# Ternary gated feed-forward, rotary grouped-query causal attention, then feed-forward again

A Trainium2 kernel in raw Bass, and a series of changes to it. Each change is traced through the code, then its result is given.

The kernel runs a normalised gated feed-forward layer over 8 tiles of 512 tokens, then causal attention with rotary embedding over 16 batches, then the feed-forward layer again with the same ternary weights. The tensor engine forms products in eight PSUM banks, which the feed-forward and attention phases share under different names. The scalar engine computes Silu, the exponentials and the upper fp16 halves; the vector engine computes products, statistics and residuals; the GpSimd engine computes lower halves, rotary sums and normalisation. The sync engine issues the transposing DMAs, among them those for the normalised rows and the probabilities. Attention is a software pipeline in which a step handles several head pairs at different lags, and counting semaphores alone order the engines.

## The inputs

The reference program's inputs, by name, type and shape:

~~~text
L0_attn_x: float32 [16, 256, 256]
L0_attn_Wq: float32 [256, 2048]
L0_attn_Wk: float32 [256, 512]
L0_attn_Wv: float32 [256, 512]
L0_attn_Wo: float32 [2048, 256]
L0_attn_head_scale: float32 [1, 16, 1, 1]
L0_ffn_W_up: float32 [1024, 256]
L0_ffn_W_gate: float32 [1024, 256]
L0_ffn_W_down: float32 [256, 1024]
~~~

## The kernel

This version passes the check below. Parts that the changes do not touch are left out, as marked.

~~~python
from contextlib import ExitStack
import numpy as np
import concourse.bass as bass
from concourse import mybir
F32 = mybir.dt.float32
F16 = mybir.dt.float16
ALU = mybir.AluOpType
ACT = mybir.ActivationFunctionType
AX = mybir.AxisListType
BATCH, SEQ, D = 16, 256, 256
HEADS, KV, DH = 16, 4, 128
E = 1024
TOK = BATCH * SEQ
P = 128
DC = D // P
FC = E // P
TILE = 512
TILES = TOK // TILE
SUB = TILE // P
PAIRS = HEADS // 2
STEPS = BATCH * PAIRS
EPS = 1e-5
LNS = 16.0
WTOP = 1024.0
WMIN = 1e-12
QS = 2.0 ** -7
VS = 2.0 ** -8
PS = 2.0 ** 12
HSC = 2.0 ** -5
MASKED = -1e36
def program(nc, x, wq, wk, wv, wo, hscale, wu, wg, wd, cos_t, sin_t, out):
    ctx = ExitStack()
    with ctx:
        def sb(name, shape, dt):
            return ctx.enter_context(nc.sbuf_tensor(name, shape, dt))
        def pb(name):
            return ctx.enter_context(nc.psum_tensor(name, [P, 512], F32))
        def sem(name):
            return ctx.enter_context(nc.semaphore(name))
        X = sb("X", [P, TOK // P * D], F32)
        XX = sb("XX", [P, BATCH * 2 * DC * SEQ], F16)
        XXB = XX[:, :].rearrange("p (b m) -> p b m", b=BATCH)
        NHL = sb("NHL", [P, 2, 2, 512], F16)
        NHL2 = sb("NHL2", [P, 2, 512], F16)
        TU = sb("TU", [P, DC, E], F16)
        TG = sb("TG", [P, DC, E], F16)
        TD = sb("TD", [P, FC, D], F16)
        WQH, WQL = (sb(n, [P, DC, HEADS * DH], F16) for n in ("WQH", "WQL"))
        WKH, WKL = (sb(n, [P, DC, KV * DH], F16) for n in ("WKH", "WKL"))
        WVH, WVL = (sb(n, [P, DC, KV * DH], F16) for n in ("WVH", "WVL"))
        WOH, WOL = (sb(n, [P, HEADS, D], F16) for n in ("WOH", "WOL"))
        ARENA = sb("ARENA", [P, 8192], F32)
        RQ, RO = ARENA[:, 0:4096], ARENA[:, 4096:8192]
        OH = ARENA[:, 0:2048].bitcast(F16)
        OL = ARENA[:, 2048:4096].bitcast(F16)
        XN7 = ARENA[:, 4096:5120].rearrange("p (t c s d) -> p t c s d", t=2, c=DC, s=2)
        IDF = sb("IDF", [P, P], F32)
        ONES = sb("ONES", [P, P], F32)
        MASK = sb("MASK", [P, 2 * P], F32)
        SCR = sb("SCR", [P, 9216], F32)
        RU, RG, RD = X[:, 4096:6144], X[:, 6144:8192], SCR[:, 4096:6144]
        RK, RV = SCR[:, 7168:8192], SCR[:, 8192:9216]
        def pieces(lo, hi, dt, b):
            a = SCR[:, lo:hi]
            return (a.bitcast(dt) if dt is not F32 else a).rearrange("p (b n) -> p b n", b=b)
        SG, H32 = pieces(0, 1024, F32, 2), pieces(1024, 2048, F32, 2)
        HH, HL = pieces(2048, 3072, F16, 4), pieces(3072, 4096, F16, 4)
        XN = SCR[:, 6144:7168].rearrange("p (t c s d) -> p t c s d", t=2, c=DC, s=2)
        M1, M2 = pieces(0, 1024, F32, 2), pieces(1024, 2048, F32, 2)
        QF, KF = pieces(3072, 4096, F32, 2), pieces(4096, 5120, F32, 2)
        VH, VL = (ARENA[:, lo:lo + 512].bitcast(F16).rearrange("p (g n) -> p g n", g=2) for lo in (6656, 7168))
        EX = SCR[:, 5632:7168].rearrange("p (b n) -> p b n", b=2)
        PR = ARENA[:, 5120:6656].bitcast(F16).rearrange("p (b n) -> p b n", b=2)
        PT = SCR[:, 7168:8704].bitcast(F16).rearrange("p (b k n) -> p b k n", b=2, k=12)
        XN2 = SCR[:, 8704:9216].rearrange("p (c s d) -> p c s d", c=DC, s=2)
        COS = sb("COS", [P, 256], F32)
        SIN = sb("SIN", [P, 256], F32)
        ST = sb("ST", [P, 4, 6], F32)
        MV = sb("MV", [P, 4, 2], F32)
        VE = sb("VE", [P, 4], F32)
        RSTD = sb("RSTD", [P, 4], F32)
        NB = sb("NB", [P, 4], F32)
        NEGHALF = sb("NEGHALF", [P, 4], F32)
        WARM = sb("WARM", [P, 2], F32)
        HS = sb("HS", [P, HEADS], F32)
        PSUMS = sb("PSUMS", [P, 4], F32)
        FSC = sb("FSC", [P, 4], F32)
        FHALF = sb("FHALF", [P, 4], F32)
        FNEG = sb("FNEG", [P, 4], F32)
        FREC = sb("FREC", [P, 4], F32)
        SU16 = sb("SU16", [P, 1], F32)
        CS = sb("CS", [P, 1], F32)
        CY0 = sb("CY0", [P, 1], F32)
        CY = sb("CY", [P, 1], F32)
        PMAX = sb("PMAX", [P, 16], F32)
        PM4 = sb("PM4", [P, P], F32)
        AMC = sb("AMC", [P, 1], F32)
        AMD = sb("AMD", [P, 4], F32)
        AMG = sb("AMG", [P, 4], F32)
        AREC = sb("AREC", [P, 4], F32)
        AFAC = sb("AFAC", [P, 4], F32)
        SCQ0 = sb("SCQ0", [P, 1], F32)
        SCQ = sb("SCQ", [P, 1], F32)
        CW0 = sb("CW0", [P, 1], F32)
        CW = sb("CW", [P, 1], F32)
        NM = sb("NM", [P, 2, 4], F32)
        RS = sb("RS", [P, 2, 4], F32)
        RI = sb("RI", [P, 2, 4], F32)
        bank = [pb(f"bank{i}") for i in range(8)]
        UB, GB, YB, TB = bank[0:2], bank[2:4], bank[4:6], bank[6:8]
        FTOT = [YB[i % 2][:, 0:1] for i in range(3)]
        AMAX = TB[1][:, 0:4]
        PJ, SBK, OB, WB, RB = bank[0:2], bank[2:4], (bank[4], bank[6]), bank[5], bank[7]
# ... lines 114 to 132 left out
        half_done, out_done = sem("last_sums_half_done"), sem("out_done")
        proj, swap, mul, add, v_hi, v_lo = (
            sem(n) for n in ("proj_done", "rope_swapped", "rope_mul", "rope_add", "v_hi", "v_lo"))
        s_done, mx, ex, rcp, pn = (
            sem(n) for n in ("scores_done", "max_done", "exp_done", "recip_done", "probs_normed"))
        pt_t = [sem(f"probs_turned{i}") for i in range(2)]
        p_hi, p_lo, o_done, oh, ol = (
            sem(n) for n in ("probs_hi", "probs_lo", "o_done", "o_hi", "o_lo"))
        w_done, x2, a_st, a_mv, a_ve, a_rs, a_xn, a_hi, a_lo, a_x = (
            sem("at_" + n) for n in ("wo_done", "x2", "stats", "meanvar", "vareps", "rstd", "xn", "hi", "lo", "turned"))
        xv = x.rearrange("b (t p) d -> p (b t) d", p=P)
        ov = out.rearrange("b (t p) d -> p (b t) d", p=P)
        XV = X[:, :].rearrange("p (j d) -> p j d", d=D)
        def wait(eng, s, value):
            if not isinstance(value, int) or value > 0:
                eng.wait_ge(s, value)
        def wait_alone(eng, s, value):
            if not isinstance(value, int):
                value = eng.to_reg(value)
                eng.wait_ge(consts, 5)
            eng.wait_ge(s, value)
        BLOCKS = ((0, 128), (128, 384))
        flat = lambda a: a[:, :, :].rearrange("p c n -> p (c n)")
        CUTS = [(RQ, WQH, WQL, 1024, 0), (RK, WKH, WKL, 256, 1), (RV, WVH, WVL, 256, 2), (RO, WOH, WOL, 1024, 3)]
        CUT0 = 4
        LAG = 3
        TERNARY = {-1: [(0, 0), (1, 0)], 0: [(0, 1), (1, 1), (0, 2)], 1: [(2, 0)], 2: [(2, 1), (1, 2)], 4: [(0, 3), (1, 3)],
                   5: [(2, 2)], 7: [(2, 3)]}
        ORDER = [q for f in TERNARY for q in TERNARY[f]]
        MAXIMA = {9: [(1, 0)], 13: [(0, 1)], 15: [(0, 0)], 18: [(2, 0), (3, 0)], 20: [(0, 2)], 21: [(3, 3)], 22: [(0, 3), (3, 1)],
                  29: [(3, 2)]}
        def quarter(i, q):
            raw, t = ((RU, TU), (RG, TG), (RD, TD))[i]
            if i < 2:
                cut = lambda a: a[:, :, q * 256:(q + 1) * 256]
                return cut(raw.rearrange("p (c e) -> p c e", c=DC)), cut(t)
            return raw[:, q * 512:(q + 1) * 512], flat(t)[:, q * 512:(q + 1) * 512]
        def real(b, i, lag):
            return not isinstance(b, int) or 0 <= PAIRS * b + i - lag < STEPS
        NORMS = {}
        def norm_job(q, tile, stats, bias, center, hi, lo):
            for work, piece in (("stats", stats), ("bias", bias), ("center", center), ("hi", hi), ("lo", lo)):
                NORMS.setdefault((work, piece), []).append((q, tile))
        norm_job(1, 1, -1, 1, 2, 3, 3)
        for n in range(1, TILES):
            at = FC * n
            if n < TILES - 1:
                norm_job(2 * n, n + 1, at, at + 2, at + 3, at + 3, at + 3)
                norm_job(2 * n + 1, n - 1, at + 4, at + 6, at + 7, at + 9, at + 9)
            else:
                norm_job(2 * n, n - 1, at + 3, at + 5, at + 6, at + 6, at + 7)
        def norms(work, n, f):
            return NORMS.get((work, FC * n + f), ())
        def turned_ahead(q):
            return (q + 1) % 2, q // 2
        def ends(b):
            return None if isinstance(b, int) and not 0 <= b - 2 < BATCH else b - 2
        def x_tile(n, part, c):
            return XXB[:, bass.ds(2 * n, 2), part * 512 + c * SEQ:part * 512 + (c + 1) * SEQ]
        def x_rows(b, part, c, lo=0, size=SEQ):
            return XX[:, bass.ds(b * 1024 + (part * 512 + c * SEQ + lo), size)]
        def batches(eng, body):
            body(0)
            body(1)
            with eng.Fori(2, BATCH) as b:
                body(b)
            body(BATCH)
        def for_tiles(eng, body):
            body(0)
            with eng.Fori(1, TILES) as n:
                body(n)
        block = ctx.enter_context(nc.Block())
        @block.sync
        def _(sp):
# ... lines 207 to 225 left out
            def turn_rows(e):
                if isinstance(e, int):
                    sp.wait_ge(a_lo, e + 1)
                else:
                    ready = sp.to_reg(e + 1)
                    sp.wait_ge(consts, 5)
                    sp.wait_ge(a_lo, ready)
                sp.dma_start_transpose(XX[:, bass.ds(e * 1024, 1024)].rearrange("p (k n) -> p k n", n=P),
                                       NHL2[:, :, :].rearrange("p m n -> p (m n)")).then_inc(a_x, 16)
            turn_norm(1, 1, 1)
            sp.wait_ge(tern[0], 4)
# ... lines 237 to 242 left out
            def turn_probs(par):
                sp.dma_start_transpose(PT[:, par, :, :], PR[:, par, :]).then_inc(pt_t[par], 16)
            def batch(b):
                for i in range(PAIRS):
# ... lines 247 to 257 left out
                    if isinstance(b, int) and (b, i) == (0, 3):
                        turn_norm(2 * TILES - 1, TILES - 1, 1)
                    if i == 2 and ends(b) is not None:
                        turn_rows(ends(b))
            batches(sp, batch)
            turn_rows(BATCH - 1)
            with sp.Fori(0, TILES - 1) as n:
                sp.wait_ge(ff[1]["x_done"], n * SUB + SUB)
# ... lines 266 to 272 left out
        def _(gp):
# ... lines 274 to 284 left out
            def rstd(q):
                wait(gp, ln_xn, 4 * q)
                wait_alone(gp, ln_mv, 4 * q + 4)
                gp.tensor_scalar(VE[:, :], MV[:, :, 1], 1.0 / LNS ** 2, EPS / LNS ** 2, ALU.mult, ALU.add).then_inc(ln_ve, 1)
                gp.wait_ge(ln_ve, q + 1)
                gp.tensor_tensor(RSTD[:, :], VE[:, :], NEGHALF[:, :], ALU.pow).then_inc(ln_rs, 1)
            def ffn(layer, n):
                s = ff[layer]
                for f in range(FC):
                    gp.wait_ge(s["hh_done"], FC * n + f + 1)
                    gp.tensor_tensor(HL[:, f % 4, :], H32[:, f % 2, :], HH[:, f % 4, :], ALU.subtract).then_inc(s["hl_done"], 1)
                    if layer == 0:
                        for q, _ in norms("stats", n, f):
                            rstd(q)
                    if layer == 1 and isinstance(n, int) and n == 0 and f == 0:
                        rows_rstd(BATCH - 1)
            def rope_add(r, m, dst, scored):
                wait(gp, s_done, scored)
                gp.wait_ge(mul, r + 1)
                gp.tensor_tensor(dst, M1[:, m, :], M2[:, m, :], ALU.add).then_inc(add, 1)
            def rows_rstd(e):
                wait_alone(gp, a_mv, 2 * e + 2)
                gp.tensor_scalar(VE[:, 0:2], MV[:, 0:2, 1], 1.0 / LNS ** 2, EPS / LNS ** 2, ALU.mult, ALU.add).then_inc(a_ve, 1)
                gp.wait_ge(a_ve, e + 1)
                gp.tensor_tensor(RSTD[:, 0:2], VE[:, 0:2], NEGHALF[:, 0:2], ALU.pow).then_inc(a_rs, 1)
            def norm(e, par):
                wait_alone(gp, rcp, e + 1)
                for hh in range(2):
                    for blk, (lo, hi) in enumerate(BLOCKS):
                        c, lo, hi = 2 * hh + blk, 384 * hh + lo, 384 * hh + hi
                        last = gp.tensor_scalar(EX[:, par, lo:hi], EX[:, par, lo:hi], RI[:, par, c:c + 1], PS, ALU.mult, ALU.mult)
                last.then_inc(pn, 1)
            def batch(b):
                for i in range(PAIRS):
# ... lines 319 to 329 left out
                    if real(b, i, 2):
                        norm(t - 2, i % 2)
                    if i == 0 and ends(b) is not None:
                        rows_rstd(ends(b))
                    if isinstance(b, int) and (b, i) == (0, 1):
# ... lines 335 to 338 left out
            for n in range(TILES):
                ffn(0, n)
            batches(gp, batch)
            for_tiles(gp, lambda n: ffn(1, n))
        @block.scalar
        def _(act):
# ... lines 345 to 347 left out
            def first_hi():
                for c in range(DC):
                    act.wait_ge(ln_t0, c + 1)
                    act.copy(x_tile(0, 0, c), TB[c][:, :].rearrange("p (t n) -> p t n", t=2)).then_inc(ln_xh0, 1)
            def norm_center(q, tile):
                act.wait_ge(ln_nb, q)
                if q == 1:
                    act.wait_ge(ln_t0, DC)
                else:
                    act.wait_ge(ln_lo, q - 1)
                for s in range(SUB):
                    act.activation(XN[:, s // 2, :, s % 2, :], X[:, tile * (SUB * D) + s * D:tile * (SUB * D) + (s + 1) * D].rearrange("p (c d) -> p c d", c=DC),
                                   ACT.Identity, bias=NB[:, s:s + 1], scale=RSTD[:, s:s + 1]).then_inc(ln_xn, 1)
            def norm_hi(q, turned, times, rows=XN):
                act.wait_ge(ln_xn, 4 * q + 4)
                wait(act, ln_x[turned], 16 * times)
                act.copy(NHL[:, :, 0, :], rows.rearrange("p t c s d -> p t (c s d)")).then_inc(ln_hi, 1)
            def high(layer, n, f):
                s = ff[layer]
                j = FC * n + f
                act.wait_ge(s["h_done"], j + 1)
                wait(act, s["down_done"], j - 3)
                act.copy(HH[:, f % 4, :], H32[:, f % 2, :]).then_inc(s["hh_done"], 1)
            def ffn(layer, n):
                s = ff[layer]
                for f in range(FC):
                    j = FC * n + f
                    act.wait_ge(s["u_done"], j + 1)
                    wait(act, s["h_done"], j - 1)
                    act.activation(SG[:, f % 2, :], UB[f % 2][:, :], ACT.Silu, scale=SU16[:, 0:1]).then_inc(s["silu_done"], 1)
                    if layer == 0 and n + f == 0:
                        act.wait_ge(ffn_raw[2], 16)
                        act.activation(flat(TD), RD, ACT.Abs, accum_out=PSUMS[:, 2:3]).then_inc(f_part[2], 1)
                    high(layer, n, f)
                    if layer == 0:
                        for q, tile in norms("center", n, f):
                            norm_center(q, tile)
                        for q, tile in norms("hi", n, f):
                            norm_hi(q, *turned_ahead(q))
                        weights(n, f)
                    if layer == 1 and isinstance(n, int) and n == 0 and f == 3:
                        rows_hi(BATCH - 1)
            def weights(n, f):
                h = FC * n + f - 10
                if 0 <= h < HEADS // 2:
                    if h == 0:
                        act.wait_ge(hs_in, 16)
                        act.wait_ge(attn_raw, 64)
                    for h in range(2 * h, 2 * h + 2):
                        act.mul(RO[:, h * D:(h + 1) * D], RO[:, h * D:(h + 1) * D], HS[:, h:h + 1]).then_inc(hs_mul, 1)
                for i, piece in enumerate((2, 2, 5, 6)):
                    if n >= CUT0 and f == piece:
                        act.wait_ge(a_sc, 1)
                        raw, hi, _, size, c = CUTS[i]
                        cols = slice((n - CUT0) * size, (n - CUT0 + 1) * size)
                        act.mul(flat(hi)[:, cols], raw[:, cols], AFAC[:, c:c + 1]).then_inc(w_hi, 1)
            def rows_hi(e):
                act.wait_ge(a_xn, 2 * e + 2)
                wait(act, a_x, 16 * e)
                act.copy(NHL2[:, 0, :], XN2.rearrange("p c s d -> p (c s d)")).then_inc(a_hi, 1)
            act.wait_ge(neghalf, 1)
            act.activation(WARM[:, 0:1], NEGHALF[:, 0:1], ACT.Silu)
            act.wait_ge(ffn_raw[0], 16)
            act.activation(flat(TU), RU, ACT.Abs, accum_out=PSUMS[:, 0:1]).then_inc(f_part[0], 1)
            first_hi()
            act.wait_ge(ffn_raw[1], 16)
            act.activation(flat(TG), RG, ACT.Abs, accum_out=PSUMS[:, 1:2]).then_inc(f_part[1], 1)
            act.wait_ge(f_sc, 1)
            for n in range(TILES):
                ffn(0, n)
            def rope_swap(r, m):
                wait(act, add, r - 1)
                for d, s in ((0, 64), (64, 0)):
                    last = act.copy(M2[d:d + 64, m, :], PJ[m][s:s + 64, :])
                last.then_inc(swap, 1)
            def batch(b):
                for i in range(PAIRS):
                    g, k = divmod(i, 4)
                    u, t = 2 * b + g, PAIRS * b + i
                    if real(b, i, 0):
                        r, m = 5 * u + 1 + k, (5 * g + 1 + k) % 2
                        if k == 0:
                            act.wait_ge(proj, 6 * u + 1)
                            if isinstance(b, int) and b + i == 0:
                                act.wait_ge(ff[0]["hl_done"], FC * TILES - 1)
                            rope_swap(r - 1, 1 - m)
                        act.wait_ge(proj, 6 * u + 2 + k)
                        if isinstance(b, int) and b + i == 0:
                            act.wait_ge(ff[0]["hl_done"], FC * TILES)
                        rope_swap(r, m)
                        if isinstance(b, int) and b + i == 0:
                            act.activation(WARM[:, 1:2], NEGHALF[:, 0:1], ACT.Exp)
                    if real(b, i, 2):
                        e, par = t - 2, i % 2
                        wait(act, p_lo, e - 1)
                        for hh in range(2):
                            act.wait_ge(mx, 2 * e + hh + 1)
                            for blk, (lo, hi) in enumerate(BLOCKS):
                                c = 2 * hh + blk
                                last = act.activation(EX[:, par, 384 * hh + lo:384 * hh + hi], SBK[hh][:, lo:hi], ACT.Exp, bias=NM[:, par, c:c + 1],
                                                      scale=-1.0, accum_out=RS[:, par, c:c + 1])
                            last.then_inc(ex, 1)
                    if real(b, i, 3):
                        e, par = t - 3, (i - 3) % 2
                        act.wait_ge(pn, e + 1)
                        wait(act, pt_t[par], 16 * (4 * b + (i - 3) // 2))
                        act.copy(PR[:, par, 0:768], EX[:, par, :]).then_inc(p_hi, 1)
                    if k == 3 and real(b, i, 0):
                        act.wait_ge(proj, 6 * u + 6)
                        wait(act, o_done, 4 * u - 4)
                        act.mul(VH[:, g, :], RB[:, :], VS).then_inc(v_hi, 1)
                    if real(b, i, 5):
                        e = t - 5
                        act.wait_ge(o_done, e + 1)
                        h = 2 * ((i - 5) % PAIRS) * SEQ
                        act.mul(OH[:, h:h + 2 * SEQ], OB[(i - 5) % 2][:, :], 1.0 / PS).then_inc(oh, 1)
                    if i == 2 and ends(b) is not None:
                        rows_hi(ends(b))
                    if isinstance(b, int) and (b, i) == (0, 3):
                        norm_hi(2 * TILES - 1, *turned_ahead(2 * TILES - 1), XN7)
            batches(act, batch)
            for_tiles(act, lambda n: ffn(1, n))
        @block.tensor
        def _(pe):
            def first_turn():
                for s in range(SUB):
                    pe.wait_ge(ln_xn, s + 1)
                for c in range(DC):
                    for s in range(SUB):
                        last = pe.transpose(TB[c][:, s * P:(s + 1) * P], XN[:, s // 2, c, s % 2, :], IDF[:, :])
                    last.then_inc(ln_t0, 1)
            def keep_warm(times):
                for _ in range(times):
                    pe.matmul(GB[1][:, 0:P], IDF[:, :], IDF[:, :], start=True, stop=True)
            def total(i):
                if i == 0:
                    pe.wait_ge(ones, 1)
                if i == 2:
                    pe.wait_ge(f_sc, 1)
                pe.wait_ge(f_part[i], 1)
                pe.matmul(FTOT[i], ONES[:, :], PSUMS[:, i:i + 1], start=True, stop=True).then_inc(f_tot, 1)
            def largest():
                pe.wait_ge(ones, 2)
                pe.wait_ge(a_part, 11)
                pe.transpose(TB[0][:, 0:P], PM4[:, :], IDF[:, :]).then_inc(a_turn, 1)
            def largest_everywhere():
                pe.wait_ge(a_diag, 2)
                pe.matmul(AMAX, ONES[:, :], AMD[:, :], start=True, stop=True).then_inc(a_tot, 1)
            def up(layer, n, f):
                s = ff[layer]
                j = FC * n + f
                making = layer == 0 and isinstance(n, int) and n == 0 and f % 2 == 0
                if making:
                    pe.wait_ge(tern[0], f // 2 + 1)
                wait(pe, s["silu_done"], j - 1)
                for a in range(2):
                    if making and f == 0:
                        pe.wait_ge((ln_xh0, ln_xl0)[a], 2)
                    for c in range(DC):
                        last = pe.matmul(UB[f % 2][:, :], TU[:, c, f * P:(f + 1) * P], x_tile(n, a, c),
                                         start=a + c == 0, stop=a + c == 2)
                last.then_inc(s["u_done"], 1)
                if making:
                    pe.wait_ge(tern[1], f // 2 + 1)
                wait(pe, s["h_done"], j - 1)
                for a in range(2):
                    for c in range(DC):
                        last = pe.matmul(GB[f % 2][:, :], TG[:, c, f * P:(f + 1) * P], x_tile(n, a, c),
                                         start=a + c == 0, stop=a + c == 2)
                last.then_inc(s["g_done"], 1)
            def down(layer, n, f):
                s = ff[layer]
                j = FC * n + f
                pe.wait_ge(s["hl_done"], j + 1)
                if f == 0:
                    wait(pe, s["x_done"], SUB * n - SUB // 2 if not isinstance(n, int) or n > 0 else 0)
                if isinstance(n, int) and n == 0:
                    if layer == 0 and f % 2 == 0:
                        pe.wait_ge(tern[2], f // 2 + 1)
                    if layer == 1 and f == 0:
                        pe.wait_ge(x2, 2 * BATCH)
                for sub in range(SUB):
                    if f == 0 and sub == SUB // 2:
                        wait(pe, s["x_done"], SUB * n)
                    for a, hs in enumerate((HH, HL)):
                        last = pe.matmul(YB[sub // 2][:, (sub % 2) * D:(sub % 2 + 1) * D], hs[:, f % 4, sub * P:(sub + 1) * P],
                                         TD[:, f, :], start=f == 0 and a == 0 and sub % 2 == 0,
                                         stop=f == FC - 1 and a == 1, skip_group_check=True)
                    if layer == 1 and isinstance(n, int) and (n, f, sub) == (TILES - 1, FC - 1, 1):
                        last.then_inc(half_done, 1)
                last.then_inc(s["down_done"], 1)
            def pairs(dst, lh, ll, rh, rl, n, start, stop):
                todo = [(l, r, c) for l, r in ((lh, rh), (lh, rl), (ll, rh)) for c in range(n)]
                for x, (l, r, c) in enumerate(todo):
                    last = pe.matmul(dst, l(c), r(c), start=start and x == 0, stop=stop and x == len(todo) - 1,
                                     skip_group_check=True)
                return last
            def project_qk(dst, wh, wl, h0, b):
                for hh in range(2):
                    w = slice((h0 + hh) * DH, (h0 + hh + 1) * DH)
                    last = pairs(dst[:, hh * SEQ:(hh + 1) * SEQ], lambda c: wh[:, c, w], lambda c: wl[:, c, w],
                                 lambda c: x_rows(b, 0, c), lambda c: x_rows(b, 1, c), DC, hh == 0, hh == 1)
                last.then_inc(proj, 1)
            def ffn(layer, n, prev):
                for f in range(FC):
                    up(layer, n, f)
                    if layer == 0 and isinstance(n, int) and n + f == 0:
                        total(2)
                    if layer == 0 and (n, f) == (CUT0 - 1, FC - 1):
                        largest()
                    if layer == 0 and (n, f) == (CUT0, 0):
                        largest_everywhere()
                    if layer == 0 and isinstance(n, int) and (n, f) == (TILES - 1, FC - 1):
                        pe.wait_ge(w_ready, 4 * len(CUTS))
                        pe.wait_ge(ff[0]["silu_done"], FC * TILES - 1)
                        pe.wait_ge(ln_x[1], 16 * (TILES - 1))
                        project_qk(PJ[0], WKH, WKL, 0, 0)
                    if f >= LAG:
                        down(layer, n, f - LAG)
                    elif prev:
                        down(layer, n - 1, f + FC - LAG)
            pe.wait_ge(consts, 5)
            keep_warm(20)
            first_turn()
            total(0)
            keep_warm(8)
            total(1)
            ffn(0, 0, False)
            for n in range(1, TILES):
                if n == 1:
                    pe.wait_ge(ln_x[1], 16)
                else:
                    pe.wait_ge(ln_x[0], 16 * (n - 1))
                ffn(0, n, True)
            def project_v(dst, b, g):
                for j in range(2):
                    w = slice(g * 256, g * 256 + 256)
                    last = pairs(dst[:, j * 256:(j + 1) * 256], lambda c: x_rows(b, 0, c, j * P, P), lambda c: x_rows(b, 1, c, j * P, P),
                                 lambda c: WVH[:, c, w], lambda c: WVL[:, c, w], DC, j == 0, j == 1)
                last.then_inc(proj, 1)
            def scores(t, i, u):
                pe.wait_ge(add, 5 * u + i % 4 + 2)
                g, kv = i // 4, i % 4 // 2
                for hh in range(2):
                    wait(pe, ex, 2 * t + hh - 1)
                    bk = SBK[hh]
                    for blk, (lo, hi) in enumerate(BLOCKS):
# ... lines 595 to 598 left out
            def values(t, i, u, done):
                g, kv = i // 4, i % 4 // 2
                pe.wait_ge(v_lo, u + 1)
                wait(pe, ol, t - 1)
                ob = OB[i % 2]
                pe.wait_ge(pt_t[i % 2], done)
                v = [[a[:, g, (2 * j + kv) * DH:(2 * j + kv + 1) * DH] for j in range(2)] for a in (VH, VL)]
                for hh in range(2):
                    ph, pl = (PT[:, i % 2, b0 + 3 * hh:b0 + 3 * hh + 3, :].rearrange("p k n -> p (k n)") for b0 in (0, 6))
                    o = hh * SEQ
                    pairs(ob[:, o:o + 256], lambda c: v[0][0], lambda c: v[1][0],
                          lambda c: ph[:, 0:256], lambda c: pl[:, 0:256], 1, hh == 0, False)
                    last = pairs(ob[:, o + 128:o + 256], lambda c: v[0][1], lambda c: v[1][1],
                                 lambda c: ph[:, 256:384], lambda c: pl[:, 256:384], 1, False, hh == 1)
                last.then_inc(o_done, 1)
            def output(b, i):
                pe.wait_ge(ol, PAIRS * (b - 1) + i + 1)
                if i == 0:
                    wait(pe, x2, 2 * (b - 1))
                for h in (2 * i, 2 * i + 1):
                    for j in range(2):
                        rows = slice(h * SEQ + j * P, h * SEQ + (j + 1) * P)
                        last = pairs(WB[:, j * 256:(j + 1) * 256], lambda c: OH[:, rows], lambda c: OL[:, rows],
                                     lambda c: WOH[:, h, :], lambda c: WOL[:, h, :], 1, h == 0 and j == 0, h == HEADS - 1 and j == 1)
                if i == PAIRS - 1:
                    last.then_inc(w_done, 1)
            def batch(b):
                for i in range(PAIRS):
                    g, k = divmod(i, 4)
                    u, t = 2 * b + g, PAIRS * b + i
                    unit = lambda lag: 2 * b + (i - lag) // 4
                    if real(b, i, 0):
                        r, m = 5 * u + 1 + k, (5 * g + 1 + k) % 2
                        if k == 0 and (not isinstance(b, int) or b + i > 0):
                            wait(pe, mul, r - 2)
                            project_qk(PJ[1 - m], WKH, WKL, 2 * g, b)
                        wait(pe, mul, r - 1)
                        if isinstance(b, int) and b + i == 0:
                            pe.wait_ge(ff[0]["silu_done"], FC * TILES)
                        project_qk(PJ[m], WQH, WQL, 8 * g + 2 * k, b)
                        if isinstance(b, int) and b + i == 0:
                            for f in range(FC - LAG, FC):
                                down(0, TILES - 1, f)
                    if real(b, i, 2):
                        scores(t - 2, (i - 2) % PAIRS, unit(2))
                    if isinstance(b, int) and b == BATCH:
                        for pair in {2: (2, 3), 3: (4,), 4: (5,)}.get(i, ()):
                            output(b, pair)
                    if real(b, i, 5):
                        if isinstance(b, int) and (b, i) == (0, 5):
                            pe.wait_ge(ln_x[1], 16 * TILES)
                        values(t - 5, (i - 5) % PAIRS, unit(5), 16 * (4 * b + (i - 5) // 2 + 1))
                    if real(b, i, 0) and k == 3:
                        wait(pe, v_lo, u)
                        if isinstance(b, int) and b == 0:
                            pe.wait_ge(ln_x[0], 16 * (TILES - 1))
                        project_v(RB, b, g)
                    if not isinstance(b, int) or 0 < b < BATCH or b == BATCH and i in (0, 1, 6, 7):
                        output(b, i)
            batches(pe, batch)
            pe.wait_ge(a_x, 16 * (BATCH - 1))
            ffn(1, 0, False)
            with pe.Fori(1, TILES) as n:
                pe.wait_ge(a_x, 16 * BATCH)
                ffn(1, n, True)
            for f in range(FC - LAG, FC):
                down(1, TILES - 1, f)
        @block.vector
        def _(ve):
            def stats(q, tile):
                for s in range(SUB):
                    ve.bn_stats(ST[:, s, :], X[:, bass.ds(tile * (SUB * D) + s * D, D)]).then_inc(ln_st, 1)
                for s in range(SUB):
                    wait_alone(ve, ln_st, 4 * q + s + 1)
                    ve.bn_aggr(MV[:, s, :], ST[:, s, :]).then_inc(ln_mv, 1)
            def center(q, tile, rows=XN):
                ve.wait_ge(ln_rs, q + 1)
                if isinstance(q, int) and q == 1:
# ... lines 677 to 682 left out
            def first_lo():
                for c in range(DC):
                    ve.wait_ge(ln_xh0, c + 1)
                    ve.tensor_tensor(x_tile(0, 1, c), TB[c][:, :].rearrange("p (t n) -> p t n", t=2), x_tile(0, 0, c),
                                     ALU.subtract).then_inc(ln_xl0, 1)
            def norm_lo(q, rows=XN):
                ve.wait_ge(ln_hi, q)
                ve.tensor_tensor(NHL[:, :, 1, :], rows.rearrange("p t c s d -> p t (c s d)"), NHL[:, :, 0, :],
                                 ALU.subtract).then_inc(ln_lo, 1)
# ... lines 692 to 704 left out
            def norm_bias(q):
                ve.wait_ge(ln_rs, q + 1)
                ve.scalar_tensor_tensor(NB[:, :], MV[:, :, 0], -1.0, RSTD[:, :], ALU.mult, ALU.mult).then_inc(ln_nb, 1)
            def ffn(layer, n, prev):
                s = ff[layer]
                for f in range(FC):
                    j = FC * n + f
                    ve.wait_ge(s["silu_done"], j + 1)
                    ve.wait_ge(s["g_done"], j + 1)
                    wait(ve, s["hl_done"], j - 1)
                    ve.scalar_tensor_tensor(H32[:, f % 2, :], SG[:, f % 2, :], CS[:, 0:1], GB[f % 2][:, :],
                                            ALU.mult, ALU.mult).then_inc(s["h_done"], 1)
                    if layer == 0 and n == 0 and f in TERNARY:
                        ternary(f)
                    if layer == 1 and isinstance(n, int) and n == 0:
                        last_rows(f)
                    if layer == 0:
                        for q, _ in norms("lo", n, f):
                            norm_lo(q)
                    if f == LAG - 1 and prev:
                        residual(layer, n - 1)
                    if layer == 0:
                        for q, tile in norms("stats", n, f):
                            if tile < n:
                                ve.wait_ge(s["x_done"], SUB * tile + SUB)
                            stats(q, tile)
                        for q, _ in norms("bias", n, f):
                            norm_bias(q)
                        weights(n, f)
# ... lines 734 to 768 left out
            def ternary_piece(i, q):
                raw, t = quarter(i, q)
                ve.tensor_scalar(t, raw, FNEG[:, i:i + 1], None, ALU.is_lt).then_inc(less, 1)
                ve.wait_ge(less, ORDER.index((i, q)) + 1)
                ve.scalar_tensor_tensor(t, raw, FHALF[:, i:i + 1], t, ALU.is_gt, ALU.subtract).then_inc(tern[i], 1)
# ... lines 774 to 792 left out
            def diagonal():
                ve.wait_ge(a_turn, 1)
                ve.tensor_reduce(AMC[:, :], TB[0][:, 0:P], AX.X, ALU.max).then_inc(a_diag, 1)
                ve.wait_ge(a_diag, 1)
                ve.tensor_scalar(AMD[:, :], IDF[:, 0:4], AMC[:, 0:1], None, ALU.mult).then_inc(a_diag, 1)
# ... lines 798 to 816 left out
            for n in range(TILES):
                if 0 < n < 3:
                    ve.wait_ge(xin[n + 1], 16)
                ffn(0, n, n > 0)
            ve.wait_ge(tab_in, 32)
            def rope_mul(r, m):
                wait(ve, add, r - 1)
                ve.wait_ge(swap, r + 1)
                two = lambda a: a.rearrange("p (h n) -> p h n", h=2)
                for dst, src, tb in ((M1[:, m, :], PJ[m][:, :], COS), (M2[:, m, :], M2[:, m, :], SIN)):
                    last = ve.tensor_tensor(two(dst), two(src), tb[:, :].unsqueeze(1).to_broadcast([P, 2, SEQ]), ALU.mult)
                last.then_inc(mul, 1)
            def batch(b):
                for i in range(PAIRS):
                    g, k = divmod(i, 4)
                    u, t = 2 * b + g, PAIRS * b + i
                    r, m = 5 * u + 1 + k, (5 * g + 1 + k) % 2
                    if i == 0 and ends(b) is not None:
                        rows_residual(ends(b))
                    if k == 0 and real(b, i, 0):
# ... lines 837 to 855 left out
                    if real(b, i, 2):
                        ve.wait_ge(ex, 2 * e + 2)
                        wait(ve, pn, e - 1)
                        ve.reciprocal(RI[:, par, :], RS[:, par, :]).then_inc(rcp, 1)
# ... lines 860 to 863 left out
                    if k == 3 and real(b, i, 0):
                        ve.wait_ge(v_hi, u + 1)
                        ve.scalar_tensor_tensor(VL[:, g, :], RB[:, :], VS, VH[:, g, :], ALU.mult, ALU.subtract).then_inc(v_lo, 1)
                    if i == 2 and ends(b) is not None:
                        rows_lo(ends(b))
                    if i == 1 and ends(b) is not None:
                        rows_center(ends(b))
                    if i == 0 and ends(b) is not None:
                        rows_stats(ends(b))
                    if isinstance(b, int) and (b, i) == (0, 3):
# ... lines 874 to 879 left out
            def rows_residual(e):
                ve.wait_ge(w_done, e + 1)
                for j in range(2):
                    rows = X[:, bass.ds(e * (2 * D) + j * D, D)]
                    ve.scalar_tensor_tensor(rows, WB[:, j * 256:(j + 1) * 256], CW[:, 0:1], rows, ALU.mult, ALU.add).then_inc(x2, 1)
            def rows_stats(e):
                for j in range(2):
                    wait_alone(ve, x2, 2 * e + j + 1)
                    ve.bn_stats(ST[:, j, :], X[:, bass.ds(e * (2 * D) + j * D, D)]).then_inc(a_st, 1)
                for j in range(2):
                    wait_alone(ve, a_st, 2 * e + j + 1)
                    ve.bn_aggr(MV[:, j, :], ST[:, j, :]).then_inc(a_mv, 1)
            def rows_center(e):
                ve.wait_ge(a_rs, e + 1)
                wait(ve, a_lo, e)
                for j in range(2):
                    ve.tensor_scalar(XN2[:, :, j, :], X[:, bass.ds(e * (2 * D) + j * D, D)].rearrange("p (c d) -> p c d", c=DC),
                                     MV[:, j, 0:1], RSTD[:, j:j + 1], ALU.subtract, ALU.mult).then_inc(a_xn, 1)
            def rows_lo(e):
                ve.wait_ge(a_hi, e + 1)
                ve.tensor_tensor(NHL2[:, 1, :], XN2.rearrange("p c s d -> p (c s d)"), NHL2[:, 0, :],
                                 ALU.subtract).then_inc(a_lo, 1)
            def last_rows(f):
                if f == 1:
                    rows_center(BATCH - 1)
                if f == 3:
                    rows_lo(BATCH - 1)
            batches(ve, batch)
            rows_residual(BATCH - 1)
            rows_stats(BATCH - 1)
            ffn(1, 0, False)
            with ve.Fori(1, TILES) as n:
                ffn(1, n, True)
            residual(1, TILES - 1)
def rotary_tables():
    inv = (1.0 / np.float32(10000.0) ** (np.arange(0, DH, 2, dtype=np.float32) / np.float32(DH))).astype(np.float32)
    ang = (np.arange(SEQ, dtype=np.float32)[None, :] * inv[:, None]).astype(np.float32)
    c, s = np.cos(ang), np.sin(ang)
    c, s = np.float32(QS) * c.astype(np.float32), np.float32(QS) * s.astype(np.float32)
    return np.concatenate([c, c]), np.concatenate([-s, s])
def kernel(**inputs):
# ... lines 921 to 932 left out
    for name, a in data.items():
        arrays["in_" + name] = np.ascontiguousarray(a)
        args.append(nc.dram_tensor("in_" + name, a.shape, mybir.dt.from_np(a.dtype), kind="ExternalInput").ap())
    args.append(nc.dram_tensor("out", (BATCH, SEQ, D), F32, kind="ExternalOutput").ap())
# ... lines 937 to 939 left out
~~~

## The check

Each version is built for the chip and then run in the instruction-level simulator with its race detector on. The run must end, and the outputs must be finite and agree with the reference within bounds. A version can fail by a data race (a PSUM bank conflict among them), a semaphore race, a deadlock, NaN or inf, wrong values, a read of memory that it has not written, or a refusal by the build. The simulator fills memory that was never written with NaN and refuses most reads of bytes that still belong to an earlier tile.

## Change 1, to the kernel above

~~~diff
--- before.py
+++ after.py
@@ -510,6 +510,8 @@
                 if making:
                     pe.wait_ge(tern[1], f // 2 + 1)
                 wait(pe, s["h_done"], j - 1)
+                if layer == 1 and isinstance(n, int) and j < 2:
+                    pe.wait_ge(ex, 2 * STEPS - 1 + j)
                 for a in range(2):
                     for c in range(DC):
                         last = pe.matmul(GB[f % 2][:, :], TG[:, c, f * P:(f + 1) * P], x_tile(n, a, c),
@@ -548,8 +550,8 @@
                     last = pairs(dst[:, hh * SEQ:(hh + 1) * SEQ], lambda c: wh[:, c, w], lambda c: wl[:, c, w],
                                  lambda c: x_rows(b, 0, c), lambda c: x_rows(b, 1, c), DC, hh == 0, hh == 1)
                 last.then_inc(proj, 1)
-            def ffn(layer, n, prev):
-                for f in range(FC):
+            def ffn(layer, n, prev, first=0):
+                for f in range(first, FC):
                     up(layer, n, f)
                     if layer == 0 and isinstance(n, int) and n + f == 0:
                         total(2)
~~~

The change makes layer 1's first two `up` calls wait on `ex` before writing `GB`, and gives the tensor engine's `ffn` a `first` argument defaulting to 0. Two things are to be checked: whether `ex` reaches `2 * STEPS - 1 + j` without anything queued behind that wait, and whether that count implies the last reads of `SBK[j]`, the bank of `GB[j]`, are over.

With n = 0 in layer 1, j equals f, and STEPS is 128, so the new line emits a wait for 255 before `GB[0]` is written and one for 256 before `GB[1]`. The scalar engine raises `ex` twice per pair and reaches pair 127 at b = 16, i = 1. The scores of that pair come from the tensor engine's own b = 16, i = 1, and `ffn(1, 0, False)` stands behind all of `batches(pe, batch)`. By then the queue has passed `values` for pair 127, whose probabilities needed `pn` 128, which needed `rcp` 128, which needed `ex` 256. Nothing behind the wait feeds it. All four `ffn` calls pass three arguments, so f still runs 0 to 7.

`GB[j]` and `SBK[j]` are both bank 2 + j. For each `hh` the scalar engine waits for `mx`, then reads both `BLOCKS` of `SBK[hh]`, and `last` carries the increment. The Trainium skill's PSUM page calls this queue strict FIFO, with engine-attached updates firing on completion. For pair 127, the last one, `hh` 0 gives 255 and `hh` 1 gives 256, so each bank's final reads are over.

Verdict: it passes the check.

Result: the version passed the check.

## Change 2, to the kernel above

~~~diff
--- before.py
+++ after.py
@@ -644,10 +644,16 @@
                     if isinstance(b, int) and b == BATCH:
                         for pair in {2: (2, 3), 3: (4,), 4: (5,)}.get(i, ()):
                             output(b, pair)
+                    if isinstance(b, int) and (b, i) == (BATCH, 3):
+                        up(1, 0, 1)
                     if real(b, i, 5):
                         if isinstance(b, int) and (b, i) == (0, 5):
                             pe.wait_ge(ln_x[1], 16 * TILES)
                         values(t - 5, (i - 5) % PAIRS, unit(5), 16 * (4 * b + (i - 5) // 2 + 1))
+                    if isinstance(b, int) and b == BATCH and i in (2, 4):
+                        if i == 2:
+                            pe.wait_ge(a_x, 32)
+                        up(1, 0, i - 2)
                     if real(b, i, 0) and k == 3:
                         wait(pe, v_lo, u)
                         if isinstance(b, int) and b == 0:
~~~

The change issues `up(1, 0, f)` for f of 0, 1 and 2 inside the last attention batch, while `ffn(1, 0, False)` still starts at f = 0. Two things are to be checked: whether every exponential reading `SBK` has finished before these calls write `GB` in the same banks, and whether the `h_done` count `up(1, 0, 2)` awaits is reachable before the remaining `output` calls raise `w_done`.

In batch 16 the tensor engine issues the scores of pair 127 at i = 1, with `ex` waits of 253 and 254. At i = 2 it has `output(b, 2)`, `output(b, 3)` and `values` for pair 125. These need `ol` 124, which covers the `oh` of pair 123 that the scalar engine issued at i = 0, and the turned probabilities of pair 125. `a_x` at 32 concerns batches 0 and 1. Then `up(1, 0, 0)` writes `GB[0]`, bank 2; with j = 0 its `h_done` wait emits nothing. The exponentials of pair 127 with `hh` 0 read `SBK[0]`, also bank 2. They follow that `oh` on the scalar engine and raise `ex` to 255, which nothing ahead of that write on the tensor engine has awaited. The Trainium skill's PSUM page says such an overlap collides in hardware.

`up(1, 0, 2)`, at i = 4, waits for `h_done` 1. The vector engine raises it behind `rows_residual(BATCH - 1)`, which waits for `w_done` 16, raised by `output(b, 7)` at i = 7, behind that same `up`. This circle is a second fault, but the unordered write to bank 2 is issued earlier, at i = 2.

Verdict: it fails with a data race.

Result: the version failed with a data race.

~~~text
PsumBankConflict: PSUM bank conflict (core 0): PE WRITE(bank2) and the earlier Activation READ(bank2) both use PSUM bank 2, partitions 0-31, and nothing orders them: the earlier instruction is Activation instruction #1367 and engine PE is only synchronized with Activation instructions through #1365. Two engines may not access one 2048-byte PSUM bank within the same 32-partition quadrant at the same time, reads included and whether or not their bytes overlap (here partitions 0-127 on Activation and 0-127 on PE): the bank is one single-ported RAM per partition and the hardware does not arbitrate. On trn2 the NEFF runs to completion and NRT reports TRAINIUM_NC_ERROR_TYPE_PSUM_COLLISION (NRT_EXEC_COMPLETED_WITH_ERR, code 1004), a colliding read can return corrupted data and a colliding Activation or DVE write is mostly dropped; measured for every pairing of a PE write, an Activation read or write and a DVE read or write in one block, clean across quadrants and across banks. Order the two with a semaphore wait, or put them on different banks. (neuron-cc's scheduler fences such pairs, in a pass concourse does not run; Tile serializes the accesses to each PSUM bank.)
[cut]
~~~

## Change 3, to the kernel above

~~~diff
--- before.py
+++ after.py
@@ -378,7 +378,10 @@
                     if layer == 0 and n + f == 0:
                         act.wait_ge(ffn_raw[2], 16)
                         act.activation(flat(TD), RD, ACT.Abs, accum_out=PSUMS[:, 2:3]).then_inc(f_part[2], 1)
-                    high(layer, n, f)
+                    if f > 0:
+                        high(layer, n, f - 1)
+                    elif not isinstance(n, int) or n > 0:
+                        high(layer, n - 1, FC - 1)
                     if layer == 0:
                         for q, tile in norms("center", n, f):
                             norm_center(q, tile)
@@ -415,6 +418,7 @@
             act.wait_ge(f_sc, 1)
             for n in range(TILES):
                 ffn(0, n)
+            high(0, TILES - 1, FC - 1)
             def rope_swap(r, m):
                 wait(act, add, r - 1)
                 for d, s in ((0, 64), (64, 0)):
@@ -467,6 +471,7 @@
                         norm_hi(2 * TILES - 1, *turned_ahead(2 * TILES - 1), XN7)
             batches(act, batch)
             for_tiles(act, lambda n: ffn(1, n))
+            high(1, TILES - 1, FC - 1)
         @block.tensor
         def _(pe):
             def first_turn():
~~~

The change makes the scalar engine run each `high` one step later, after the next step's Silu, with one trailing call per layer. Two things are to be checked: whether every `HH` piece is still written once and in order across tile boundaries, including the `n - 1` call inside `Fori`, and whether the later `hh_done` leaves no cycle through `hl_done`, `rstd`, `rows_rstd` and `h_done`.

FC is 8, so a layer has pieces 0 to 63. Step j now issues the Silu of j and then `high` for j - 1; step 0 issues none, and the trailing call handles 63. Inside `Fori`, f = 0 calls `high` for piece 8n - 1, with `HH` slot 3, `H32` slot 1, and waits of `h_done` 8n and `down_done` 8n - 4. That gives 64 writes in order, each with its own waits inside `high`.

Product j needs `hl_done` j - 1, so piece j - 2, copied in step j - 1 before the Silu of j. `down` of j - 3 follows `up` of j and needs a piece copied in step j - 2. An `rstd` after stats piece a is awaited by `norm_bias` at a + 2, behind the Silu of a + 2; `high` of a was issued before that Silu. `rows_rstd(BATCH - 1)` follows piece 0, copied in step 1, and `rows_center` awaits it only after product 1. Layer 0's trailing call needs `h_done` 64 and `down_done` 60, and stands before `batches(act, batch)`, whose `hl_done` wait of 64 it feeds; the wait of 63 is fed by step 63. Every edge points backward.

Verdict: it passes the check.

Result: the version passed the check.

## Change 4, to the kernel above

~~~diff
--- before.py
+++ after.py
@@ -500,6 +500,8 @@
                 if making:
                     pe.wait_ge(tern[0], f // 2 + 1)
                 wait(pe, s["silu_done"], j - 1)
+                if layer == 1 and isinstance(n, int) and j < 2:
+                    pe.wait_ge(mul, 10 * BATCH)
                 for a in range(2):
                     if making and f == 0:
                         pe.wait_ge((ln_xh0, ln_xl0)[a], 2)
~~~

The change makes the first two `up` calls of layer 1 wait until `mul` reaches `10 * BATCH` before their matmuls write `UB`. Two things are to be checked: whether `rope_mul` raises `mul` to that count without needing work queued behind the wait, and whether that count implies both `rope_swap` and `rope_mul` have finished reading `PJ`, which shares its banks with `UB`.

`rope_mul` adds one to `mul` for each rope. Each of the 32 units has one K rope, 5u, and four Q ropes, 5u + 1 to 5u + 4, so the ropes are 0 to 159 and the full count is 160, which is `10 * BATCH`. The last projection for a rope is issued at b = 15, i = 7, inside `batches(pe, batch)`. At b = 16, i = 1 the tensor engine also issues the scores of pair 127, with u = 31, behind `pe.wait_ge(add, 5 * u + i % 4 + 2)`, which is 160. Each `rope_add` raises `add` once, after waiting for its own rope's `mul`. The new wait comes later on that queue, so its count is already there.

`UB` and `PJ` are both `bank[0:2]`. For rope r, `rope_swap` copies out of `PJ[m]` and raises `swap`; `rope_mul` awaits `swap` r + 1, reads `PJ[m]` in its first multiply and raises `mul` from its second. The Trainium skill's PSUM page makes the VectorE queue strict FIFO. Ropes 158 and 159 use `PJ[0]` and `PJ[1]`, so 160 covers both readers of both banks.

Verdict: it passes the check.

Result: the version passed the check.
